# A change to a kernel

A Trainium2 kernel in raw Bass. Each change is traced through the code before it is run; then its result is given, and at the end why.

## The inputs

From the reference program:

~~~python
kernel_name = 'mk_hybrid_d2_jaxref_r8_8602c6'
~~~

The reference program's inputs, by name, type and shape:

~~~text
L0_attn_a_x: float32 [1, 2048, 128]
L0_attn_a_Wq: float32 [128, 512]
L0_attn_a_Wk: float32 [128, 512]
L0_attn_a_Wv: float32 [128, 128]
L0_attn_a_Wg: float32 [128, 128]
L0_attn_a_Wgk1: float32 [128, 16]
L0_attn_a_Wgk2: float32 [16, 512]
L0_attn_a_bgk2: float32 [512]
L0_attn_a_Wo: float32 [128, 128]
L0_attn_a_gnw: float32 [32]
L0_attn_b_Lambda: float32 [64]
L0_attn_b_log_dt: float32 [1]
L0_attn_b_B: float32 [64, 128]
L0_attn_b_C: float32 [128, 64]
L0_attn_b_D: float32 [128]
L0_ffn_w1_w: float32 [512, 128]
L0_ffn_w1_s: float32 [512]
L0_ffn_w2_w: float32 [512, 128]
L0_ffn_w2_s: float32 [512]
L0_ffn_h1_w: float32 [512, 512]
L0_ffn_h1_s: float32 [512]
L0_ffn_h2_w: float32 [512, 512]
L0_ffn_h2_s: float32 [512]
L0_ffn_w3_w: float32 [128, 512]
L0_ffn_w3_s: float32 [128]
L1_attn_a_W_dkv: float32 [128, 32]
L1_attn_a_W_uk: float32 [32, 512]
L1_attn_a_W_uv: float32 [32, 512]
L1_attn_a_W_dq: float32 [128, 64]
L1_attn_a_W_uq: float32 [64, 512]
L1_attn_a_W_qr: float32 [64, 256]
L1_attn_a_W_kr: float32 [128, 32]
L1_attn_a_W_out: float32 [512, 128]
L1_attn_a_idx_wq: float32 [128, 256]
L1_attn_a_idx_wk: float32 [128, 64]
L1_attn_a_idx_w: float32 [4]
L1_attn_a_raw_delta: float32 [16]
L1_attn_b_W_q: float32 [128, 128]
L1_attn_b_b_q: float32 [128]
L1_attn_b_W_k: float32 [128, 128]
L1_attn_b_b_k: float32 [128]
L1_attn_b_W_v: float32 [128, 128]
L1_attn_b_b_v: float32 [128]
L1_attn_b_W_o: float32 [128, 128]
L1_attn_b_b_o: float32 [128]
L1_ffn_w_gate: int32 [384, 128]
L1_ffn_w_up: int32 [384, 128]
L1_ffn_w_down: int32 [128, 384]
~~~

## The kernel

This version passes the check below. Parts that the changes do not touch are left out, as marked.

~~~python
from contextlib import ExitStack
import numpy as np
import concourse.bass as bass
from concourse import mybir
F32 = mybir.dt.float32
F32R = mybir.dt.float32r
I32 = mybir.dt.int32
U32 = mybir.dt.uint32
ALU = mybir.AluOpType
ACT = mybir.ActivationFunctionType
P = 128
T = 2048
C = 512
# ... lines 14 to 16 left out
LN0 = 2
# ... lines 18 to 22 left out
KTOP, LW = 96, 64
# ... lines 24 to 30 left out
WIN = LW + GQ
# ... lines 32 to 39 left out
NM2 = HID2 // P
LH, LDK = 16, 8
INT_SCALE = float(np.float32(1.0 / 127.0))
def shape_tables():
# ... lines 44 to 46 left out
    t["center"] = (np.eye(P) - 1.0 / P).astype(f32)
# ... lines 48 to 59 left out
    half = DR // 2
# ... lines 61 to 77 left out
    first = np.broadcast_to(x < LW, (P, WIN))
    t["score_mask"] = np.where(np.concatenate([own, near], 1), 0, NEG).astype(f32)
    t["score_mask_first"] = np.where(np.concatenate([own, first], 1), 0, NEG).astype(f32)
# ... lines 81 to 89 left out
class Steps:
# ... lines 91 to 97 left out
    def did(self, ins):
        self.k += 1
        ins.then_inc(self.sem, 1)
        self.eng.wait_ge(self.sem, self.base + self.loop + self.k)
def hybrid_kernel(nc, d, out):
    with ExitStack() as ctx:
# ... lines 104 to 112 left out
        xn = sb("xn", [P, T])
# ... lines 114 to 117 left out
        ident, center, mean_col = (load(n) for n in ("ident", "center", "mean_col"))
# ... lines 119 to 146 left out
        def part(*shape, parts=P):
# ... lines 148 to 163 left out
        eG = [part(GH, P) for _ in range(2)]
        qg = [part(GH, P) for _ in range(2)]
        emG, kI, kIT, AT = (part(GH, P) for _ in range(4))
        assert at[0] == ARENA_0
        gWq, gWk, Wm = part(GH * GDK), part(GH * GDK), part(GH, GDK)
        zb = [part(GH, P) for _ in range(2)]
        decay = [part(GH, P) for _ in range(2)]
        cum = [part(GH, P) for _ in range(2)]
        og_sig = part(C)
        vt = [part(P) for _ in range(2)]
        S, S_in = [part(P) for _ in range(2)], part(P)
# ... lines 175 to 178 left out
        gate = part(T)
# ... lines 180 to 192 left out
        o_sq = [part(C) for _ in range(2)]
        o_cols = [part(C // P * GH, GDV) for _ in range(2)]
        at[0] = ARENA_0 + 18 * 512
        o_sd = part(2, C // P * GH)
# ... lines 197 to 240 left out
        i_gated, i_sq, i_sd, i_gate = over("int_gated", [NM2, C]), over("int_sq", [C]), over("int_sd", [C]), over("int_gate", [2, C // 2])
# ... lines 242 to 244 left out
        i_part, lk = over("int_part", [C // 2]), over("lin_keys", [4, P])
        KV_sb, lv = over("lin_keys_x_values", [2 * P]), over("lin_keys_values", [4, 2 * P])
        qf, lq, rd = (place(n, early_offset + 4 * a, shape) for n, a, shape in (
# ... lines 248 to 250 left out
        gate_f, up_f, down_f = (w[:].bitcast(F32) for w in (gate_w, up_w, down_w))
# ... lines 252 to 276 left out
        ln_centered, ln_squared, ln_var, ln_sd, ln_diag, ln_inv, ln_applied = (
            sem("ln_" + n) for n in ("centered", "squared", "var", "sd", "diagonal", "inverse_spread", "applied"))
        dve_step, act_step, pool_step = sem("dve_step"), sem("act_step"), sem("pool_step")
        LOADS = {
            s_tab: ["ident", "center", "mean_col", "ones", "cols", "Wgk1", "Wgk2"],
# ... lines 282 to 298 left out
        (f_w, f_x_hi, f_x, f_up, f_silu, f_gated, f_gated_hi, f_a, f_hid, f_gelu, f_gelu_hi, f_lo, f_down) = (
            sem("ffn_" + n) for n in (
                "weights_rounded", "x_hi", "x_split", "up", "silu", "gated", "gated_hi", "gated_split", "hidden",
                "gelu", "gelu_hi", "gelu_split", "down"))
# ... lines 303 to 312 left out
            sem("index_" + n) for n in ("scores", "relu", "first_head", "head_added", "picked", "permuted", "ready"))
        fixed_rows = sem("fixed_rows")
        gathered = [[sem(f"gathered{b}_{g}") for g in range(NG)] for b in range(2)]
        q_loaded, a_q = sem("queries_loaded"), sem("queries_regrouped")
        v_loaded = [sem(f"local_values_loaded{b}") for b in range(2)]
        (a_gt, a_gts, a_s, a_max, a_exp_s, a_pt, a_pts, a_pv, a_rsum, a_pn, a_otc, a_y, a_x) = (
            sem("attn_" + n) for n in (
                "rows_turned", "rows_rotated", "scores", "max", "probs", "probs_turned",
                "probs_copied", "values", "sum_inverted", "probs_normed", "out_copied", "projected",
                "added"))
        (l_q, l_qr, l_qf, l_W, l_m, l_mc, l_den, l_rd, l_qn, l_y) = (
            sem("lin_" + n) for n in (
                "q", "q_relu", "q_features", "weights_ready", "merged", "merged_copied", "den",
                "den_inverse", "q_normed", "projected"))
        e_up, e_sig, e_a, e_down, e_x, e_kv, e_lk, e_lv, e_KVs, e_KV = (
            sem("tail_" + n) for n in (
                "up", "gate", "gated", "down", "added", "kv", "keys", "values", "keys_x_values",
                "keys_x_values_added"))
        (n_w, n_x_hi, n_x, n_up, n_silu, n_gated, n_gated_hi, n_a, n_down) = (
            sem("int_" + n) for n in ("weights_ready", "x_hi", "x_split", "up", "silu", "gated", "gated_hi",
                                      "gated_split", "down"))
        stored = sem("stored")
        ATTN_LAG = 4
        PICK_SLOTS = NG * NT - 13
# ... lines 337 to 343 stand in the diff
        def pieces_at(s):
            return [(c, s - s0) for c, s0 in PIECE_SLOT.items() if 0 <= s - s0 < NPIECE]
        def piece_ends_at(s):
            return pieces_at(s - 1)
# ... lines 348 to 376 stand in the diff
            return KTOP if i == 0 else i * P + P - LW
        def index_units(i):
            W = index_width(i)
            return [(s0, min(C, W - s0), h) for s0 in range(0, W, C) for h in range(NIH)]
        UNITS_BEFORE = [sum(len(index_units(k)) for k in range(i)) for i in range(NT + 1)]
        N_ROUNDS = JG // 8
        def heads_added(u):
            return u - (u + NIH - 1) // NIH
        SUMS = [[((i, "sum", u), w + 60) for u, (_, w, _) in enumerate(index_units(i))] for i in range(NT)] + [[]]
        PICKS = [[((i, "mask", 0), 190)] +
                 [((i, what, r), index_width(i) + 60) for r in range(N_ROUNDS) for what in ("max", "index", "drop")
                  if (what, r) != ("drop", N_ROUNDS - 1)] +
                 [((i, "turn", 0), 100), ((i, "rows", 0), 100)] for i in range(NT)]
        def cost(todo):
            return sum(c for _, c in todo)
        def spread(todo, first, last):
            run, total = 0, cost(todo)
            for step, c in todo:
                SLOT_STEPS[int(first + (last - first) * run / total) + (step[1] == "rows")].append(step)
                run += c
        SLOT_STEPS = [[] for _ in range(SLOTS)]
        spread(SUMS[FRONT], 0, 1)
        start, per_slot = 1, (cost(sum(SUMS[FRONT + 1:] + PICKS[FRONT:], []))) / (PICK_SLOTS - 1)
# ... lines 400 to 411 left out
        def regroups(s):
            i, at_ = divmod(s - ATTN_LAG, NG)
# ... lines 414 to 425 left out
        LNT, X_LIN = 4 * L_INT0, 4 * L_TOPK + 4
        LNF = LNT + 2 * len(GROUP_TILES)
        NORMS = ((L_GLA, 0), (L_GLA, 1), (L_FFN0, 0), (L_FFN0, 1), (L_SSM, 0), (L_FFN1, 0), (L_SSM, 1), (L_FFN1, 1),
                 (L_TOPK, 0), (L_TOPK, 1))
        SVC_ACT = {0: ("center", 2), 1: ("columns", 2), 2: ("gate", 1), 3: ("center", 3), 4: ("columns", 3),
                   5: ("squares", 0), 6: ("gate", 2), 8: ("center", 4), 9: ("columns", 4), 10: ("squares", 1),
                   11: ("gate", 3), 12: ("squares", 2), 13: ("center", 5), 14: ("columns", 5)}
# ... lines 433 to 442 left out
        def _(sp):
# ... lines 444 to 519 left out
            for s in range(SLOTS):
# ... lines 521 to 532 left out
                i, at_ = divmod(s - ATTN_LAG, NG)
# ... lines 534 to 545 left out
        def _(pool):
            steps = Steps(pool, pool_step)
# ... lines 548 to 550 left out
            def gla():
                def out_gate(c):
                    pool.wait_ge(g_gs, c + 1)
                    pool.tensor_tensor(chunk(gate, c), chunk(gate, c), og_sig, ALU.mult).then_inc(g_gate, 1)
# ... lines 555 to 563 left out
            def x_round(R, which=(0, 1)):
                k, r = HALVES[R]
                for u in which:
                    pool.wait_ge(ln_applied, LN0 + norm_index(k, r) + u + 1)
                    if R > 0:
                        pool.wait_ge(f_up, 8 * R)
                    pool.tensor_copy(x_hi[:, u, :], xn[:, (2 * r + u) * C:(2 * r + u + 1) * C]).then_inc(f_x_hi, 1)
# ... lines 571 to 606 left out
        def _(pe):
            def mm(out_, lhsT, rhs, start=True, stop=True, **kw):
                return pe.matmul(out_, lhsT, rhs, start=start, stop=stop, **kw)
            def norm_center(k, r, which=(0, 1)):
                for u in which:
                    n = norm_index(k, r) + u
                    pe.wait_ge(x_ready, n + 1)
                    pe.wait_ge(ln_applied, LN0 + n - 1)
                    mm(bank[4 + u], center[:], chunk(x, 2 * r + u)).then_inc(ln_centered, 1)
            def norm_var(k, r, which=(0, 1)):
                for u in which:
                    pe.wait_ge(ln_squared, norm_index(k, r) + u + 1)
                    mm(bank[6 + u], ones[:], chunk(xn, 2 * r + u)).then_inc(ln_var, 1)
            def center_chunk(n, o_):
                pe.wait_ge(x_ready, n + 1)
                mm(o_, center[:], chunk(x, n % 4)).then_inc(ln_centered, 1)
# ... lines 623 to 644 left out
            def gla():
                def merge_gates():
                    strip = P // GH
                    for h in range(GH):
                        rows_ = slice(h * strip, (h + 1) * strip)
                        mm(bank[h][:, 0:P], Wgk1[rows_, :], Wgk2[rows_, :], tile_position=(h * strip, 0)).then_inc(t_wm, 1)
                def logits(m, o_):
                    pe.wait_ge(ln_applied, LN0 + m * P // C + 1)
                    for h in range(GH):
                        last = mm(o_[:, h * P:h * P + P], Wm[:, h, :], xn[:, m * P:(m + 1) * P])
                    last.then_inc(g_z, 1)
                def out_gate(c, o_):
                    mm(o_, gWg[:], chunk(xn, c)).then_inc(g_og, 1)
                def keys(n):
                    tokens = xn[:, n * P:(n + 1) * P]
# ... lines 660 to 662 left out
                    mm(bank[2][:, 0:P], tokens, gWv[:]).then_inc(g_v, 1)
                    for h in range(GH):
                        last = mm(bank[1][:, h * P:h * P + P], gWk[:, h * GDK:(h + 1) * GDK], tokens)
                    last.then_inc(g_proj, 1)
                def queries(n):
                    tokens = xn[:, n * P:(n + 1) * P]
# ... lines 669 to 671 left out
                    for h in range(GH):
                        last = mm(bank[0][:, h * P:h * P + P], gWq[:, h * GDK:(h + 1) * GDK], tokens)
                    last.then_inc(g_proj, 1)
                def act_service_read(i):
                    name, c = SVC_ACT.get(i, ("", 0))
                    if name == "center":
# ... lines 678 to 684 left out
                def act_service(i):
                    name, c = SVC_ACT.get(i, ("", 0))
                    if name == "center":
# ... lines 688 to 694 left out
                def dve_service_read(i):
                    name, c = SVC_DVE.get(i, ("", 0))
                    if name == "spread":
                        pe.wait_ge(ln_applied, LN0 + c + 1)
# ... lines 699 to 710 left out
                def tile(i, u):
# ... lines 712 to 730 left out
                    if i == 0:
                        pe.wait_ge(g_ogx, 1)
                        pe.wait_ge(ln_applied, LN0 + 2)
# ... lines 734 to 746 left out
                    for h in range(GH):
                        mm(bank[3][GDV * h:GDV * h + GDV, 0:P], vt[u][:, GDV * h:GDV * h + GDV], AT[:, h, :],
                           stop=False, tile_position=(0, GDV * h), skip_group_check=True)
                    for half in range(2):
# ... lines 751 to 755 left out
                        for h in range(GH):
                            last = mm(bank[3][GDV * h:GDV * h + GDV, lo_:hi_], S[half][:, GDV * h:GDV * h + GDV],
                                      qg[u][:, h, lo_:hi_], start=False, stop=True, tile_position=(0, GDV * h),
                                      skip_group_check=True)
# ... lines 760 to 772 left out
                pe.wait_ge(ln_applied, LN0 + 1)
# ... lines 774 to 778 left out
            def ffn_up(R, j):
                u, m = divmod(j, NM)
# ... lines 781 to 796 left out
            def ffn_half(R):
# ... lines 798 to 855 left out
                if R < 3:
                    k, r = HALVES[R + 1]
                    for u in range(2):
                        ffn_up(R + 1, u)
                        pe.wait_ge(ln_applied, LN0 + norm_index(k, r) + u + 1)
# ... lines 861 to 868 left out
            def ssm_in(r):
                pe.wait_ge(s_ssm, N_SSM)
                for u in range(2):
                    pe.wait_ge(ln_applied, LN0 + norm_index(L_SSM, r) + u + 1)
                    mm(bank[4 + u][0:64, :], sBT[:], chunk(xn, 2 * r + u)).then_inc(ss_u, 1)
# ... lines 874 to 876 left out
            def merge_weights():
                pe.wait_ge(t_w, 64)
                pe.wait_ge(ln_applied, LN0 + norm_index(L_TOPK, 0) + 2)
# ... lines 880 to 898 left out
            def piece(c, k):
                name, o_, tokens = PIECES[k], piece_bank(c, k), xn[:, c * C:(c + 1) * C]
                if c < FRONT:
                    if NPIECE * c + k >= 4:
                        bank_released(*divmod(NPIECE * c + k - 4, NPIECE))
# ... lines 904 to 907 left out
                if name == "ik":
                    pe.wait_ge(ln_applied, LN0 + 4 * L_TOPK + c + 1)
                    last = mm(o_, Wik[:], tokens)
                elif name[:2] == "iq":
                    h = int(name[2])
                    last = mm(o_, Wiq[:, h * P:(h + 1) * P], tokens)
                elif name == "cq":
                    last = mm(o_[0:DCQ, :], Wdq[:], tokens)
                elif name == "raw":
                    last = mm(o_[0:ROW, :], Wkeys[:], tokens)
# ... lines 918 to 931 left out
            def topk_front():
# ... lines 933 to 939 left out
                pe.wait_ge(ln_applied, LN0 + 4 * L_TOPK + 4)
# ... lines 941 to 967 left out
            def index_turn(i):
# ... lines 969 to 973 left out
                for tq in range(4):
                    last = mm(turned_rows[JG * tq:JG * tq + JG, :], idx_f, ident[:, tq:P:4],
                              tile_position=(0, JG * tq), skip_group_check=True)
# ... lines 977 to 1010 left out
            def values(n):
# ... lines 1012 to 1017 left out
                mm(o_, Vloc[b][:, g, :], PTl[n % 2], True, False, skip_group_check=True)
                for j in range(4):
                    last = mm(o_[:, j * w:(j + 1) * w], G[b][:, g * 4 + j, 2 * DR:ROW],
                              PTg[n % 2][:, j * w:(j + 1) * w], False, True, skip_group_check=True)
                last.then_inc(a_pv, 1)
            def out_project(i):
                pe.wait_ge(a_otc, NG * (i + 1))
                for h in range(NH):
                    last = mm(score_bank(NG * i + NG - 1)[:, 3 * P:4 * P], Muv[:, h, :], OT[i % 2][:, h, :], h == 0, h == NH - 1,
                              skip_group_check=True)
# ... lines 1028 to 1053 left out
            def tail_released(g, k):
                (name, n), L = TAIL[g][k], 2 * g + TAIL[g][k][1]
                if name == "center":
                    pe.wait_ge(ln_applied, LN0 + LNT + L + 1)
                elif name == "var":
                    pe.wait_ge(ln_sd, LNT + L + 1)
                elif name == "unit":
                    pe.wait_ge(e_a, UNITS_OF[g] + n + 1)
                elif name == "down":
                    pe.wait_ge(e_x, g + 1)
                elif name == "kv":
                    pe.wait_ge(e_lv, KV_OF[g] + n + 1)
                elif name == "lq":
                    pe.wait_ge(l_qr, n + 1)
                else:
                    pe.wait_ge(e_KV, g + 1)
            def tail_step(g, k):
                (name, n), o_, L = TAIL[g][k], tail_bank(g, k), 2 * g + TAIL[g][k][1]
                tokens = tail_tokens(g, name, n)
                W, before = tokens.stop - tokens.start, TAIL_STEPS.index((g, k)) - 2
                if g == LASTG:
                    if k >= 4:
                        tail_released(g, k - 4)
                elif before >= 0:
                    tail_released(*TAIL_STEPS[before])
                else:
                    bank_released(NCH - 1, NPIECE + before)
                if name == "center":
                    if n == 0:
                        pe.wait_ge(a_x, sum(GROUP_TILES[g]))
                    else:
                        pe.wait_ge(e_x, g + 1)
                    mm(o_[:, 0:W], center[:], x[:, tokens]).then_inc(ln_centered, 1)
                elif name == "var":
# ... lines 1088 to 1108 stand in the diff
                    last.then_inc(e_kv, 1)
                elif name == "lq":
                    pe.wait_ge(ln_applied, LN0 + LNT + 2 * n + 2)
                    mm(o_, lWqT[:], xn[:, tokens]).then_inc(l_q, 1)
                else:
                    if g == LASTG:
                        pe.wait_ge(e_KV, NCH - 1)
                        mm(o_[:, 0:2 * P], ident[:], KV_sb, True, False, skip_group_check=True)
                    pe.wait_ge(e_lk, KV_OF[g] + 2)
                    for j in range(4):
                        for o2, w_, r_ in ((o_[:, 0:P], lv[:, j, P:2 * P], lk[:, j, :]), (o_[:, P:2 * P], lk[:, j, :], ones[:])):
                            last = mm(o2, w_, r_, g != LASTG and j == 0, j == 3, skip_group_check=True)
                    last.then_inc(e_KVs, 1)
            def last_chunk():
                pe.wait_ge(a_x, NT)
# ... lines 1124 to 1131 stand in the diff
                mm(bank[4], lWqT[:], xn[:, (NCH - 1) * C:NCH * C]).then_inc(l_q, 1)
            def last_stages():
                def den(c):
                    pe.wait_ge(l_qf, c + 1)
                    mm(bank[c], KVm[:, 1, :], chunk(qf, c)).then_inc(l_den, 1)
                def merge():
                    pe.wait_ge(l_qr, NCH)
                    mm(bank[4][:, 0:P], KVm[:, 0, :], lWoT[:]).then_inc(l_m, 1)
                def project(c):
                    if c == 0:
                        pe.wait_ge(l_mc, 1)
                    if c >= 2:
                        pe.wait_ge(x_ready, X_LIN + c - 1)
                    pe.wait_ge(l_qn, c + 1)
                    mm(bank[4 + c % 2], merged, chunk(qf, c)).then_inc(l_y, 1)
                def centered(c):
                    pe.wait_ge(x_ready, X_LIN + c + 1)
                    if c >= 2:
                        pe.wait_ge(l_rd, c - 1)
                    mm(bank[(6, 7, 0, 1)[c]], center[:], chunk(x, c)).then_inc(ln_centered, 1)
                def variance(c):
                    pe.wait_ge(ln_squared, LNF + c + 1)
                    if c < 2:
# ... lines 1155 to 1158 left out
                def unit(j):
                    c, m = divmod(j, NM2)
                    if j == 0:
                        pe.wait_ge(x_ready, X_LIN + NCH)
                    elif j == 1:
                        pe.wait_ge(ln_applied, LN0 + LNF + 2)
# ... lines 1165 to 1172 left out
                def down(c):
                    if c < 2:
                        pe.wait_ge(ln_applied, LN0 + LNF + c + 3)
                    else:
                        pe.wait_ge(x_ready, X_LIN + NCH + c - 1)
                    for kk in range(NM2):
                        pe.wait_ge(n_a, NM2 * c + kk + 1)
                        w, at_ = down_w[:, kk * P:kk * P + P], c % 2 * NM2 + kk
                        mm(bank[c % 2], w, a_hi[:, at_, :], kk == 0, False)
                        last = mm(bank[c % 2], w, a_lo[:, at_, :], False, kk == NM2 - 1)
# ... lines 1183 to 1199 left out
                unit(0)
                variance(3)
                for j in range(1, NCH * NM2):
                    unit(j)
                    if j % NM2 == 1 and j > NM2:
                        down(j // NM2 - 1)
                down(NCH - 1)
# ... lines 1207 to 1216 left out
        def _(act):
            steps = Steps(act, act_step)
            fn = nc.scalar.activation
            def center_square(n, o_):
# ... lines 1221 to 1223 left out
                fn(chunk(xn, n % 4), o_, ACT.Copy)
                fn(sq[:, n % 2, :], o_, ACT.Square).then_inc(ln_squared, 1)
            def inverse_columns(n, o_):
# ... lines 1227 to 1229 left out
                steps.did(fn(sd_col[:, n % 2, :], o_[:, 0:C // P], ACT.Ln, bias=eps_col))
                fn(sd_col[:, n % 2, :], sd_col[:, n % 2, :], ACT.Exp, scale=-0.5).then_inc(ln_sd, 1)
            def gla_rms(c, o_):
# ... lines 1233 to 1235 left out
                steps.did(fn(o_sd[:, c % 2, :], o_[:, 0:C // P * GH], ACT.Ln, bias=eps_col))
                fn(o_sd[:, c % 2, :], o_sd[:, c % 2, :], ACT.Exp, scale=-0.5).then_inc(g_rms, 1)
# ... lines 1238 to 1240 left out
            def gla_square(i):
                c, j = divmod(i, C // P)
# ... lines 1243 to 1246 left out
            def gla():
                def gate_log(m):
# ... lines 1249 to 1251 left out
                    steps.did(fn(decay[m % 2], zb[m % 2], ACT.Abs))
                    steps.did(fn(decay[m % 2], decay[m % 2], ACT.Exp, scale=-1.0))
                    fn(decay[m % 2], decay[m % 2], ACT.Ln, bias=one_col).then_inc(g_ln, 1)
                def out_gate(c, o_):
# ... lines 1256 to 1259 left out
                    fn(og_sig, o_, ACT.Exp, scale=-1.0).then_inc(g_ogx, 1)
                    act.wait_ge(g_ogx, c + 1)
                    steps.did(fn(og_sig, og_sig, ACT.Ln, bias=one_col))
                    fn(og_sig, og_sig, ACT.Exp, scale=-1.0).then_inc(g_gs, 1)
                def prepare(n, u):
# ... lines 1265 to 1268 left out
                    fn(eG[u], cum[u], ACT.Exp, scale=1.0 / 16)
                    fn(emG, cum[u], ACT.Exp, scale=-1.0 / 16).then_inc(g_exp, 1)
# ... lines 1271 to 1273 left out
                def service(i):
                    name, c = SVC_ACT.get(i, ("", 0))
                    if name == "center":
# ... lines 1277 to 1310 left out
            def norm_square(k, r, which=(0, 1)):
                for u in which:
                    act.wait_ge(ln_centered, norm_index(k, r) + u + 1)
                    fn(chunk(xn, 2 * r + u), bank[4 + u], ACT.Square).then_inc(ln_squared, 1)
            def norm_spread(k, r, which=(0, 1)):
                if (k, r) != (L_TOPK, 1) and which != (0,):
                    act.preload_act_table_set("natural_log_exp_and_others")
                for u in which:
                    act.wait_ge(ln_var, norm_index(k, r) + u + 1)
                    own = chunk(xn, 2 * r + u)
                    steps.did(fn(own, bank[6 + u], ACT.Ln, scale=1.0 / P, bias=eps_col))
                    fn(own, own, ACT.Exp, scale=-0.5).then_inc(ln_sd, 1)
            def ffn_half(R):
                for j in range(2 * NM):
# ... lines 1325 to 1327 left out
                    fn(f_silu_sb[:, j % 2, :], bank[2 * (j % 2)], ACT.Silu, scale=w1s[:, j % NM:j % NM + 1])\
# ... lines 1329 to 1338 left out
                if R == 0:
                    act.wait_ge(s_ssm, N_SSM)
                    fn(a_exp, lam[:], ACT.Exp)
                    fn(a_dt, log_dt[:], ACT.Exp).then_inc(ss_a, 1)
                    act.wait_ge(ss_a, 2)
                    fn(a_dec, a_neg, ACT.Exp, scale=-1.0).then_inc(ss_a, 1)
                act.preload_act_table_set("gelu_and_others")
                for q in range(4 * NM):
# ... lines 1347 to 1352 left out
                    fn(f_full[:, q % 4, :], bank[m], ACT.Gelu, scale=sc[:, m:m + 1]).then_inc(f_gelu, 1)
# ... lines 1354 to 1374 left out
            def piece(c, k):
                name, o_ = PIECES[k], piece_bank(c, k)
                at_, ring = slice(c * C, (c + 1) * C), slice(c % 2 * C, c % 2 * C + C)
# ... lines 1378 to 1388 left out
                elif name == "raw":
# ... lines 1390 to 1392 left out
                    steps.did(fn(raw[0:2 * DR, :], o_[0:2 * DR, :], ACT.Abs))
                elif name[:2] == "qp":
                    if name == "qp0":
                        act.wait_ge(t_rot, 4 * c)
                    steps.did(fn(mu[:, int(name[2]), :], o_, ACT.Abs))
# ... lines 1398 to 1406 left out
            def piece_exp(c, k):
                if softplus_of(c, k):
                    a = softplus_of(c, k)[0]
                    steps.did(fn(a, a, ACT.Exp, scale=-1.0))
# ... lines 1411 to 1440 left out
            def index_relu(i, k):
# ... lines 1442 to 1447 left out
                if h == 0:
# ... lines 1449 to 1451 left out
                    fn(I_s[:, i % 2, s0:s0 + w], relu[:, 0, 0:w], ACT.Copy, scale=iw[:, 0:1]).then_inc(i_first, 1)
# ... lines 1453 to 1462 left out
            def probs(n):
# ... lines 1464 to 1466 left out
                fn(Pr[n % 2], Sm[n % 2], ACT.Exp, scale=-1.0, bias=least[:, n % 2:n % 2 + 1],
                   accum_out=ssum[:, n % 2:n % 2 + 1]).then_inc(a_exp_s, 1)
            def probs_norm(n):
                b = n % 2
                act.wait_ge(a_exp_s, n + 1)
                steps.did(fn(rsum[:, b:b + 1], ssum[:, b:b + 1], ACT.Ln))
                fn(rsum[:, b:b + 1], rsum[:, b:b + 1], ACT.Exp, scale=-1.0).then_inc(a_rsum, 1)
                act.wait_ge(a_rsum, n + 1)
                fn(Pr[n % 2], Pr[n % 2], ACT.Copy, scale=rsum[:, n % 2:n % 2 + 1]).then_inc(a_pn, 1)
# ... lines 1476 to 1489 left out
            def topk():
# ... lines 1491 to 1516 left out
                        tail_gate(c, k)
                act.wait_ge(t_store_l, STORES_L * NCH)
                steps.leave(steps.k, 1)
            def tail_step(g, k):
                (name, n), o_, L = TAIL[g][k], tail_bank(g, k), 2 * g + TAIL[g][k][1]
                tokens = tail_tokens(g, name, n)
                W = tokens.stop - tokens.start
                if name == "center":
                    act.wait_ge(ln_centered, LNT + L + 1)
                    if L == 0:
                        act.wait_ge(t_rot, 4 * NCH)
                        act.wait_ge(t_store_q, STORES_Q * NCH)
                        act.wait_ge(t_store_g, STORES_Q * NCH)
                    else:
                        act.wait_ge(ln_var, LNT + L)
                    fn(i_sq[:, 0:W], o_[:, 0:W], ACT.Square).then_inc(ln_squared, 1)
                elif name == "var":
                    act.wait_ge(ln_var, LNT + L + 1)
                    if L >= 1:
                        act.wait_ge(ln_applied, LN0 + LNT + L)
                    steps.did(fn(i_sd[:, 0:W], o_[:, 0:W], ACT.Ln, scale=1.0 / P, bias=eps_col))
                    fn(i_sd[:, 0:W], i_sd[:, 0:W], ACT.Exp, scale=-0.5).then_inc(ln_sd, 1)
                elif name == "unit":
                    U = UNITS_OF[g] + n
# ... lines 1541 to 1556 stand in the diff
                if c >= 2:
                    act.wait_ge(l_qf, c - 1)
                fn(lq[:, c % 2, :], o_, ACT.Relu, bias=lbq[:]).then_inc(l_qr, 1)
            def last_chunk():
                for k in range(len(FINAL)):
                    tail_step(LASTG, k)
                    tail_log(LASTG, k)
                    tail_gate(LASTG, k)
                lin_queries(NCH - 1, bank[4])
            def last_stages():
                def den_inverse(c):
                    act.wait_ge(l_den, c + 1)
                    steps.did(fn(rd[:, c, :], bank[c], ACT.Ln, bias=eps_lin_col))
                    fn(rd[:, c, :], rd[:, c, :], ACT.Exp, scale=-1.0).then_inc(l_rd, 1)
                def square(c):
                    act.wait_ge(ln_centered, LNF + c + 1)
                    if c >= 2:
                        act.wait_ge(ln_var, LNF + c - 1)
                    fn(f_sq[:, c % 2, :], bank[(6, 7, 0, 1)[c]], ACT.Square).then_inc(ln_squared, 1)
                def spread_inverse(c):
                    act.wait_ge(ln_var, LNF + c + 1)
                    if c >= 2:
                        act.wait_ge(ln_applied, LN0 + LNF + c - 1)
                    steps.did(fn(f_sd[:, c % 2, :], bank[2 + c % 2], ACT.Ln, scale=1.0 / P, bias=eps_col))
                    fn(f_sd[:, c % 2, :], f_sd[:, c % 2, :], ACT.Exp, scale=-0.5).then_inc(ln_sd, 1)
                def x_round(c):
                    act.wait_ge(ln_applied, LN0 + LNF + c + 1)
                    if c >= 2:
                        act.wait_ge(n_up, NM2 * (c - 1))
                    fn(x_hi[:, c % 2, :], chunk(xn, c), ACT.Copy).then_inc(n_x_hi, 1)
                def gated_round(j):
                    c, m = divmod(j, NM2)
# ... lines 1589 to 1591 left out
                    fn(a_hi[:, c % 2 * NM2 + m, :], f_full[:, j % 4, :], ACT.Copy).then_inc(n_gated_hi, 1)
# ... lines 1593 to 1607 left out
                for j in range(NCH * NM2):
# ... lines 1609 to 1611 left out
                    fn(f_silu_sb[:, j % 2, :], bank[4 + 2 * (j % 2)], ACT.Silu, scale=INT_SCALE).then_inc(n_silu, 1)
                    if j >= 1:
                        gated_round(j - 1)
                    if j in (NM2, 2 * NM2):
                        x_round(j // NM2 + 1)
                gated_round(NCH * NM2 - 1)
# ... lines 1618 to 1621 left out
            steps.leave(steps.k, 1)
# ... lines 1623 to 1627 left out
        def _(dve):
            v = nc.vector
            steps = Steps(dve, dve_step)
            def diagonal(n):
# ... lines 1632 to 1634 left out
                v.tensor_tensor(inv_diag[:, n % 2, :].rearrange("p (j t) -> p j t", t=P),
                                ident[:].unsqueeze(1).to_broadcast([P, C // P, P]),
                                sd_col[:, n % 2, :].unsqueeze(2).to_broadcast([P, C // P, P]), ALU.mult)\
                    .then_inc(ln_diag, 1)
            def apply_inverse(n, o_):
                dve.wait_ge(ln_inv, n + 1)
                v.tensor_tensor(chunk(xn, n % 4), chunk(xn, n % 4), o_, ALU.mult).then_inc(ln_applied, 1)
            def gla_normed(c, o_):
                dve.wait_ge(g_ort, c + 1)
                v.tensor_tensor(chunk(oT, c), chunk(oT, c), o_, ALU.mult).then_inc(g_on, 1)
# ... lines 1645 to 1647 left out
            def gla_read_out(n):
                dve.wait_ge(g_osq, n + 1)
                dve.wait_ge(g_gate, n * P // C + 1)
                tokens = slice(n * P, (n + 1) * P)
                v.scalar_tensor_tensor(oT[:, tokens], bank[3][:, 0:P], gnw[:], gate[:, tokens], ALU.mult, ALU.mult)\
# ... lines 1653 to 1655 left out
            def gla():
# ... lines 1657 to 1660 left out
                def cumulate(m):
                    dve.wait_ge(g_ln, m + 1)
                    steps.did(v.scalar_tensor_tensor(decay[m % 2], zb[m % 2], 0.0, decay[m % 2], ALU.min, ALU.subtract))
                    if m >= 2:
                        dve.wait_ge(g_exp, m - 1)
                    v.tensor_tensor_scan(cum[m % 2].rearrange("p h t -> p (h t)"), scan_keep[:],
                                         decay[m % 2].rearrange("p h t -> p (h t)"), 0.0, ALU.mult, ALU.add).then_inc(g_G, 1)
                def scale_k(n):
                    dve.wait_ge(g_exp, n + 1)
                    dve.wait_ge(g_proj, 2 * n + 1)
                    v.tensor_tensor(kI, heads(bank[1]), emG, ALU.mult).then_inc(g_qk, 1)
                def scale_q(n, u):
                    dve.wait_ge(g_proj, 2 * n + 2)
                    v.scalar_tensor_tensor(qg[u], heads(bank[0]), GDK ** -0.5, eG[u], ALU.mult, ALU.mult)\
# ... lines 1675 to 1683 left out
                def tile(i, u):
# ... lines 1685 to 1687 left out
                    v.tensor_tensor(AT, heads(bank[5]), gla_mask[:].unsqueeze(1).to_broadcast([P, GH, P]),
                                    ALU.mult).then_inc(g_AT, 1)
# ... lines 1690 to 1696 left out
                    for half in range(2):
# ... lines 1698 to 1700 left out
                        steps.did(v.tensor_tensor(S_in, S[half], bank[6 + half][:, 0:P], ALU.add))
# ... lines 1702 to 1704 left out
                        v.tensor_tensor(heads(S[1 - half]), heads(S_in),
                                        eG[u][:, :, end:end + 1].to_broadcast([P, GH, GDV]), ALU.mult)\
# ... lines 1707 to 1735 left out
            def norm_apply(k, r, which=(0, 1)):
                for u in which:
                    dve.wait_ge(ln_sd, norm_index(k, r) + u + 1)
                    own = chunk(xn, 2 * r + u)
                    v.tensor_tensor(own, bank[4 + u], own, ALU.mult).then_inc(ln_applied, 1)
            def x_rest(R, which=(0, 1)):
                for u in which:
                    c = 2 * (R % 2) + u
                    dve.wait_ge(f_x_hi, 2 * R + u + 1)
                    v.tensor_tensor(x_lo[:, u, :], chunk(xn, c), x_hi[:, u, :], ALU.subtract).then_inc(f_x, 1)
# ... lines 1746 to 1751 left out
            def ffn_half(R):
# ... lines 1753 to 1755 left out
                for j in range(2 * NM):
# ... lines 1757 to 1762 left out
                    v.scalar_tensor_tensor(f_full[:, j % 4, :], bank[2 * (j % 2) + 1], w2s[:, m:m + 1],
                                           f_silu_sb[:, j % 2, :], ALU.mult, ALU.mult).then_inc(f_gated, 1)
# ... lines 1765 to 1804 left out
            def add_down(R, u):
                c = 2 * (R % 2) + u
                dve.wait_ge(f_down, 2 * R + u + 1)
                v.scalar_tensor_tensor(chunk(x, c), bank[6 + u], w3s[:], chunk(x, c), ALU.mult, ALU.add).then_inc(x_ready, 1)
            def ssm_decay():
                dve.wait_ge(ss_a, 1)
                v.tensor_tensor(a_neg, a_exp, a_dt, ALU.mult).then_inc(ss_a, 1)
                steps.did(v.memset(keep, 1.0))
                dve.wait_ge(ss_a, 3)
                steps.did(v.tensor_scalar(keep, keep, a_dec, None, ALU.mult))
            def ssm_scan(c):
# ... lines 1816 to 1818 left out
                v.tensor_tensor_scan(chunk(states, c), keep, bank[4 + c % 2][0:64, :],
                                     states[:, c * C - 1:c * C] if c else 0.0, ALU.mult, ALU.add).then_inc(ss_x, 1)
            def ssm_direct(c):
                steps.did(v.scalar_tensor_tensor(chunk(x, c), chunk(xn, c), sD[:], chunk(x, c), ALU.mult, ALU.add))
# ... lines 1823 to 1825 left out
            def piece_end(c, k):
                name, o_ = PIECES[k], piece_bank(c, k)
                at_, ring = slice(c * C, (c + 1) * C), slice(c % 2 * C, c % 2 * C + C)
# ... lines 1829 to 1843 left out
            def keys_rotate(c):
                at_ = slice(c * C, (c + 1) * C)
                dve.wait_ge(t_rawd, c + 1)
                dve.wait_ge(t_krope, 16 * (c + 1))
                v.tensor_tensor(KL[0:2 * DR, at_], raw[0:2 * DR, :], key_rope, ALU.mult).then_inc(t_kl, 1)
            def queries_rotate(c, half):
                which, b = divmod(half, 2)
# ... lines 1851 to 1857 left out
                v.tensor_tensor(rot_tmp[:, 0, :], mu[:, 0, :], f0, ALU.mult)
                steps.did(v.tensor_tensor(rot_tmp[:, 1, :], mu[:, 1, :], f1, ALU.mult))
                v.tensor_tensor(rot[:, half, :], rot_tmp[:, 0, :], rot_tmp[:, 1, :], op).then_inc(t_rot, 1)
                dve.wait_ge(t_rot, 4 * c + half + 1)
            def topk_front():
# ... lines 1863 to 1890 left out
                steps.leave(steps.k, 1)
            def pick(i, what, k):
                W = index_width(i)
                sc = I_s[:, i % 2, 0:W]
                best = top8[:, 8 * (k % N_ROUNDS):8 * (k % N_ROUNDS) + 8]
                if what == "sum":
# ... lines 1897 to 1906 left out
                    v.scalar_tensor_tensor(s_, r_, iw[:, h:h + 1], s_, ALU.mult, ALU.add).then_inc(i_used, 1)
                elif what == "mask":
                    dve.wait_ge(i_used, heads_added(UNITS_BEFORE[i + 1]))
                    if i == 0:
                        steps.did(v.tensor_tensor(sc, sc, index_mask_first[:], ALU.add))
                    else:
                        steps.did(v.tensor_tensor(sc[:, W - P:W], sc[:, W - P:W], index_mask[:], ALU.add))
                elif what == "max":
                    steps.did(v.max(best, sc))
                elif what == "index":
                    steps.did(v.max_index(idx_u[:, 8 * k:8 * k + 8], best, sc))
                elif what == "drop":
                    steps.did(v.match_replace(sc, best, sc, TAKEN))
# ... lines 1920 to 1927 left out
            def rows_rotate(n):
# ... lines 1929 to 1931 left out
                v.tensor_tensor(GT[n % 2].rearrange("r (j p) -> r j p", j=4), bank[2][0:ROW, :].rearrange("r (j p) -> r j p", j=4),
                                rank_rope[:].unsqueeze(1).to_broadcast([ROW, 4, P]), ALU.mult).then_inc(a_gts, 1)
            def row_max(n):
# ... lines 1935 to 1940 left out
                v.tensor_tensor_reduce(out=Sm[b], in0=score_bank(n)[:, 0:KEYS], in1=mask[:], scale=-SCALE,
# ... lines 1942 to 1947 left out
            def topk():
# ... lines 1949 to 1952 left out
                    if 0 <= n - 3 < GROUPS and (n - 3) % NG == NG - 1:
                        add_tile((n - 3) // NG)
                    todo = list(SLOT_STEPS[s])
                    while todo and todo[0][1] != "sum":
                        pick(*todo.pop(0))
                    if 0 <= n < GROUPS:
                        row_max(n)
                    for step in todo:
                        pick(*step)
                    for c, k in piece_ends_at(s):
                        piece_end(c, k)
                        if PIECES[k] == "qp0":
                            keys_rotate(c)
                    for c, half in turns_at(s):
                        queries_rotate(c, half)
                    for c, k in tail_at(s - 1):
                        tail_step(c, k)
                steps.leave(steps.k, 1)
            def tail_step(g, k):
                (name, n), o_, L = TAIL[g][k], tail_bank(g, k), 2 * g + TAIL[g][k][1]
                tokens = tail_tokens(g, name, n)
                W = tokens.stop - tokens.start
                if name == "var":
# ... lines 1976 to 1990 stand in the diff
                    v.scalar_tensor_tensor(x[:, tokens], o_[:, 0:W], INT_SCALE, x[:, tokens], ALU.mult, ALU.add).then_inc(e_x, 1)
                elif name == "kv":
                    K = KV_OF[g] + n
                    dve.wait_ge(e_kv, K + 1)
                    dve.wait_ge(e_KVs, K // 2)
                    both = lv[:, 2 * n:2 * n + 2, :]
                    v.tensor_tensor(both, o_.rearrange("p (j a) -> p j a", j=2), lbkv[:].unsqueeze(1).to_broadcast([P, 2, 2 * P]),
                                    ALU.add).then_inc(e_lv, 1)
                    dve.wait_ge(e_lv, K + 1)
                    for j in range(2):
                        at_ = tokens.start // P + j
                        last = v.tensor_scalar(lk[:, 2 * n + j, :], lv[:, 2 * n + j, 0:P], 0.0, decay_col[:, at_:at_ + 1],
                                               ALU.max, ALU.mult)
                    last.then_inc(e_lk, 1)
                elif name == "KV" and g < LASTG:
                    dve.wait_ge(e_KVs, g + 1)
                    if g == 0:
                        v.tensor_copy(KV_sb, o_[:, 0:2 * P]).then_inc(e_KV, 1)
                    else:
                        dve.wait_ge(e_KV, g)
                        v.tensor_tensor(KV_sb, KV_sb, o_[:, 0:2 * P], ALU.add).then_inc(e_KV, 1)
                elif name == "lq":
                    lin_queries(n)
            def lin_queries(c):
# ... lines 2015 to 2017 left out
                v.tensor_tensor(qf[:, c * C:(c + 1) * C], lq[:, c % 2, :], decay_row[:, c * C:(c + 1) * C],
                                ALU.mult).then_inc(l_qf, 1)
            def last_chunk():
                for k in range(len(FINAL)):
                    tail_step(LASTG, k)
                dve.wait_ge(e_KVs, NCH)
                v.tensor_tensor(KVm, tail_bank(LASTG, len(FINAL) - 1)[:, 0:2 * P].rearrange("p (a e) -> p a e", a=2),
                                same_head[:].unsqueeze(1).to_broadcast([P, 2, P]), ALU.mult).then_inc(l_W, 1)
                lin_queries(NCH - 1)
            def last_stages():
                def q_norm(c):
                    dve.wait_ge(l_rd, c + 1)
                    v.tensor_tensor(chunk(qf, c), chunk(qf, c), rd[:, c, :], ALU.mult).then_inc(l_qn, 1)
# ... lines 2031 to 2034 left out
                def normalize(c):
                    dve.wait_ge(ln_sd, LNF + c + 1)
                    v.tensor_tensor(chunk(xn, c), bank[(6, 7, 0, 1)[c]], f_sd[:, c % 2, :], ALU.mult).then_inc(ln_applied, 1)
                def x_rest(c):
                    dve.wait_ge(n_x_hi, c + 1)
                    v.tensor_tensor(x_lo[:, c % 2, :], chunk(xn, c), x_hi[:, c % 2, :], ALU.subtract).then_inc(n_x, 1)
                def gated_rest(j):
                    c, m = divmod(j, NM2)
                    dve.wait_ge(n_gated_hi, j + 1)
                    at_ = c % 2 * NM2 + m
                    v.tensor_tensor(a_lo[:, at_, :], f_full[:, j % 4, :], a_hi[:, at_, :], ALU.subtract).then_inc(n_a, 1)
                def add_down(c):
                    dve.wait_ge(n_down, c + 1)
                    v.scalar_tensor_tensor(chunk(x, c), bank[c % 2], INT_SCALE, chunk(x, c), ALU.mult, ALU.add)\
# ... lines 2049 to 2063 left out
                for j in range(NCH * NM2):
# ... lines 2065 to 2067 left out
                    v.scalar_tensor_tensor(f_full[:, j % 4, :], bank[5 + 2 * (j % 2)], INT_SCALE, f_silu_sb[:, j % 2, :],
                                           ALU.mult, ALU.mult).then_inc(n_gated, 1)
                    if j >= 1:
                        gated_rest(j - 1)
                    if j in (NM2, 2 * NM2):
                        x_rest(j // NM2 + 1)
                    if j % NM2 == 2 and j > NM2:
                        add_down(j // NM2 - 1)
                gated_rest(NCH * NM2 - 1)
                add_down(NCH - 1)
            v.engine_nop().then_inc(ln_applied, LN0)
# ... lines 2079 to 2083 left out
            steps.leave(steps.k, 1)
# ... lines 2085 to 2112 left out
    half = DR // 2
# ... lines 2114 to 2143 left out
~~~

## The check

Each version is built for the chip and then run in the instruction-level simulator with its race detector on. The run must end, and the outputs must be finite and agree with the reference within bounds. A version can fail by a data race, a semaphore race, a deadlock, NaN or inf, wrong values, a read of memory that it has not written, or a refusal by the build. The simulator fills memory that was never written with NaN and refuses most reads of bytes that still belong to an earlier tile.

## Change 1, to the kernel above

~~~diff
--- before.py
+++ after.py
@@ -337,7 +337,7 @@
         SLOTS = NG * NT + ATTN_LAG + 4
         PIECES = ("ik", "iq0", "iq1", "iq2", "iq3", "cq", "raw", "qp0", "qp1", "rows", "ql0", "ql1")
         NPIECE = len(PIECES)
-        TAIL_SLOT = {0: 52, 1: 75, 2: 103, 3: 122}
+        TAIL_SLOT = {0: 52, 1: 75, 2: 103, 3: 122, 4: 129}
         PIECE_SLOT = {2: 5, 3: 30}
         def piece_bank(c, k):
             return bank[(NPIECE * c + k) % 4] if c < FRONT else bank[(3, 5)[k % 2]]
@@ -348,29 +348,33 @@
         def turns_at(s):
             return [(c, s - s0 - NPIECE) for c, s0 in PIECE_SLOT.items() if 0 <= s - s0 - NPIECE < 4]
         UNITS, HALF = 2 * NM2, C // 2
-        GROUP_TILES = ((0, 4), (4, 4), (8, 4), (12, 2), (14, 2))
+        GROUP_TILES = ((0, 4), (4, 4), (8, 4), (12, 2), (14, 1), (15, 1))
         LASTG = len(GROUP_TILES) - 1
         WHOLE = (("center", 0), ("var", 0), *(("unit", u) for u in range(UNITS)), ("down", 0), ("center", 1), ("var", 1),
                  ("kv", 0), ("kv", 1), ("KV", 0))
-        NEXT = (("center", 0), ("var", 0), ("unit", 0), ("unit", 1), ("unit", 2), ("lq", 0), ("down", 0), ("lq", 1),
-                ("center", 1), ("var", 1), ("lq", 2))
-        FINAL = (("kv", 0), ("center", 0), ("var", 0), ("unit", 0), ("unit", 1), ("unit", 2), ("down", 0), ("center", 1),
-                 ("var", 1), ("kv", 1), ("KV", 0))
-        TAIL = (WHOLE, WHOLE, WHOLE, NEXT, FINAL)
-        TAIL_AT = ((0, 1, 3, 4, 5, 6, 7, 8, 10, 12, 13, 15, 16, 18),) * 3 + ((0, 1, 3, 4, 5, 6, 7, 8, 9, 10, 12),)
+        ONCE = (("center", 0), ("var", 0), *(("unit", u) for u in range(NM2)))
+        NEXT = (*ONCE, ("lq", 0), ("down", 0), ("center", 1), ("var", 1))
+        THEN = (*ONCE, ("lq", 1), ("down", 0), ("lq", 2), ("center", 1), ("var", 1))
+        FINAL = (("kv", 0), *ONCE, ("down", 0), ("center", 1), ("var", 1), ("kv", 1), ("KV", 0))
+        TAIL = (WHOLE, WHOLE, WHOLE, NEXT, THEN, FINAL)
+        TAIL_AT = ((0, 1, 3, 4, 5, 6, 7, 8, 10, 12, 13, 15, 16, 18),) * 3 + ((0, 1, 2, 3, 4, 5, 5, 6, 6), (0, 1, 2, 3, 4, 5, 5, 6, 6, 6))
         TAIL_STEPS = [(g, k) for g, todo in enumerate(TAIL) for k in range(len(todo))]
-        UNITS_OF = (0, UNITS, 2 * UNITS, 3 * UNITS, 3 * UNITS + NM2)
-        KV_OF = (0, 2, 4, None, 6)
+        UNITS_OF = (0, UNITS, 2 * UNITS, 3 * UNITS, 3 * UNITS + NM2, 3 * UNITS + 2 * NM2)
+        KV_OF = (0, 2, 4, None, None, 6)
         def tail_at(s):
             return [(g, k) for g, s0 in TAIL_SLOT.items() for k, at_ in enumerate(TAIL_AT[g]) if s == s0 + at_]
         def tail_bank(g, k):
             return bank[k % 4] if g == LASTG else bank[(3, 5)[TAIL_STEPS.index((g, k)) % 2]]
+        def unit_at(g, n):
+            W = GROUP_TILES[g][1] * P
+            m, part = divmod(n, max(W // HALF, 1))
+            return m, slice(part * HALF, part * HALF + min(W, HALF)), min(W, HALF)
         def tail_tokens(g, name, n):
             t0, nt = GROUP_TILES[g]
             if name == "lq":
                 return slice(n * C, (n + 1) * C)
             if name == "kv":
-                first = (LASTG - 1 if g == LASTG else g)
+                first = (LASTG - 2 if g == LASTG else g)
                 t0, nt = GROUP_TILES[first][0] + 2 * n, 2
             return slice(t0 * P, (t0 + nt) * P)
         def index_width(i):
@@ -1088,21 +1092,21 @@
                     pe.wait_ge(ln_squared, LNT + L + 1)
                     mm(o_[:, 0:W], ones[:], i_sq[:, 0:W]).then_inc(ln_var, 1)
                 elif name == "unit":
-                    m, half = divmod(n, W // HALF)
-                    some = xn[:, tokens.start + half * HALF:tokens.start + (half + 1) * HALF]
+                    m, part_, w = unit_at(g, n)
+                    some = xn[:, tokens.start + part_.start:tokens.start + part_.stop]
                     if n == 0:
                         pe.wait_ge(n_w, 3)
                         pe.wait_ge(ln_applied, LN0 + LNT + 2 * g + 1)
-                    mm(o_[:, 0:HALF], gate_f[:, m * P:m * P + P], some, skip_group_check=True)
-                    mm(o_[:, HALF:C], up_f[:, m * P:m * P + P], some, skip_group_check=True).then_inc(e_up, 1)
+                    mm(o_[:, 0:w], gate_f[:, m * P:m * P + P], some, skip_group_check=True)
+                    mm(o_[:, HALF:HALF + w], up_f[:, m * P:m * P + P], some, skip_group_check=True).then_inc(e_up, 1)
                 elif name == "down":
-                    pe.wait_ge(e_a, UNITS_OF[g] + NM2 * W // HALF)
+                    pe.wait_ge(e_a, UNITS_OF[g] + NM2 * max(W // HALF, 1))
                     for kk in range(NM2):
                         last = mm(o_[:, 0:W], down_f[:, kk * P:kk * P + P], i_gated[:, kk, 0:W], kk == 0, kk == NM2 - 1)
                     last.then_inc(e_down, 1)
                 elif name == "kv":
                     pe.wait_ge(s_lin, N_LIN)
-                    pe.wait_ge(ln_applied, LN0 + LNT + 2 * (g - 1 if (g, n) == (LASTG, 0) else g) + 2)
+                    pe.wait_ge(ln_applied, LN0 + LNT + 2 * (g - 2 if (g, n) == (LASTG, 0) else g) + 2)
                     for j in range(2):
                         last = mm(o_[:, 2 * P * j:2 * P * (j + 1)], xn[:, tokens.start + j * P:tokens.start + (j + 1) * P],
                                   lWkvT[:], skip_group_check=True)
@@ -1124,8 +1128,8 @@
                 pe.wait_ge(a_gts, GROUPS)
                 pe.wait_ge(i_relu, UNITS_BEFORE[NT])
                 pe.wait_ge(i_idx, NT)
-                tail_released(LASTG - 1, len(NEXT) - 2)
-                tail_released(LASTG - 1, len(NEXT) - 1)
+                tail_released(LASTG - 1, len(THEN) - 2)
+                tail_released(LASTG - 1, len(THEN) - 1)
                 for k in range(len(FINAL)):
                     tail_step(LASTG, k)
                 pe.wait_ge(ln_applied, LN0 + LNT + 2 * LASTG + 2)
@@ -1541,16 +1545,17 @@
                     act.wait_ge(e_up, U + 1)
                     if U >= 2:
                         act.wait_ge(e_a, U - 1)
-                    steps.did(fn(i_gate[:, n % 2, :], o_[:, 0:HALF], ACT.Exp, scale=-INT_SCALE))
+                    w = unit_at(g, n)[2]
+                    steps.did(fn(i_gate[:, n % 2, 0:w], o_[:, 0:w], ACT.Exp, scale=-INT_SCALE))
                 elif name == "lq":
                     lin_queries(n, o_)
             def tail_log(g, k):
                 if TAIL[g][k][0] == "unit":
-                    e = i_gate[:, TAIL[g][k][1] % 2, :]
+                    e = i_gate[:, TAIL[g][k][1] % 2, 0:unit_at(g, TAIL[g][k][1])[2]]
                     steps.did(fn(e, e, ACT.Ln, bias=one_col))
             def tail_gate(g, k):
                 if TAIL[g][k][0] == "unit":
-                    e = i_gate[:, TAIL[g][k][1] % 2, :]
+                    e = i_gate[:, TAIL[g][k][1] % 2, 0:unit_at(g, TAIL[g][k][1])[2]]
                     fn(e, e, ACT.Exp, scale=-1.0).then_inc(e_sig, 1)
             def lin_queries(c, o_):
                 act.wait_ge(l_q, c + 1)
@@ -1976,15 +1981,15 @@
                     dve.wait_ge(ln_sd, LNT + L + 1)
                     v.tensor_tensor(xn[:, tokens], tail_bank(g, k - 1)[:, 0:W], i_sd[:, 0:W], ALU.mult).then_inc(ln_applied, 1)
                 elif name == "unit":
-                    m, half = divmod(n, W // HALF)
+                    m, part_, w = unit_at(g, n)
                     dve.wait_ge(e_sig, UNITS_OF[g] + n + 1)
                     if n == 0:
                         dve.wait_ge(e_down, g)
                     if n >= 1:
                         dve.wait_ge(e_a, UNITS_OF[g] + n)
-                    e = i_gate[:, n % 2, :]
-                    steps.did(v.scalar_tensor_tensor(i_part, o_[:, 0:HALF], INT_SCALE, e, ALU.mult, ALU.mult))
-                    v.scalar_tensor_tensor(i_gated[:, m, half * HALF:(half + 1) * HALF], o_[:, HALF:C], INT_SCALE, i_part,
+                    e = i_gate[:, n % 2, 0:w]
+                    steps.did(v.scalar_tensor_tensor(i_part[:, 0:w], o_[:, 0:w], INT_SCALE, e, ALU.mult, ALU.mult))
+                    v.scalar_tensor_tensor(i_gated[:, m, part_], o_[:, HALF:HALF + w], INT_SCALE, i_part[:, 0:w],
                                            ALU.mult, ALU.mult).then_inc(e_a, 1)
                 elif name == "down":
                     dve.wait_ge(e_down, g + 1)
~~~

### Trace

1. The hunks, in diff order.
   - Slot tables: `TAIL_SLOT` gains `4: 129`.
   - `GROUP_TILES` splits `(14, 2)` into `(14, 1), (15, 1)`, so LASTG goes from 4 to 5. New ONCE/NEXT/THEN/FINAL, `TAIL_AT`, `UNITS_OF`, `KV_OF`; new `unit_at`; the `kv` tokens move to `LASTG - 2`.
   - PE `unit`, `down`, `kv`: widths, the e_a target and the ln_applied target.
   - PE `last_chunk`: releases of THEN's last two steps.
   - ACT `unit`, `tail_log`, `tail_gate`: i_gate cut to w.
   - DVE `unit`: i_part, i_gate and i_gated cut to w.

2. Table lengths. Old NEXT had units 0, 1, 2 at W = 256, so NM2 = 3 and UNITS = 6. ONCE has 5 entries, NEXT 9, THEN 10. The `TAIL_AT` rows have 9 and 10 entries. FINAL has 1 + 5 + 3 + 2 = 11 steps in the old order. `UNITS_OF` is 0, 6, 12, 18, 21, 24, which matches 6, 6, 6, 3, 3, 3 units. The lengths close.

3. Does `unit_at` keep the old shapes? For W = 512, `divmod(n, 2)` gives parts 0:256 and 256:512 with w = 256, as before. For W = 256 the divisor is 1, part 0:256. For W = 128, `max(0, 1)` gives 1, so part is 0:128 and w = 128. PE writes `o_[:, 0:w]` and `o_[:, HALF:HALF + w]`; ACT and DVE read exactly those columns. `down` reads `i_gated[:, kk, 0:W]` with W = 128, which the three units wrote. No unwritten byte is read. The operands remain fp32 tiles at 4-byte starts, and 512 columns fill one bank, the limit the Trainium skill's PSUM page gives for one matmul.

4. Keys and values in FINAL. With LASTG = 5, `first` = 3, t0 = 12 + 2n: n = 0 covers tiles 12 and 13, n = 1 covers 14 and 15. The `kv` 0 wait is 2·3 + 2, both norms of group 3. The `kv` 1 wait is 2·5 + 2; group 4's norms precede that on the same counter. `KV_OF[5]` = 6 continues from groups 0 to 2, and the KV seed waits `e_KV, NCH - 1` = 3, one from each of those groups. This closes.

5. Is i_gate reused too early across groups? Unit U = 20 (group 3, n = 2) uses slot 0, and U = 21 (group 4, n = 0) uses slot 0 too, while ACT waits only `e_a, U - 1` = 20. But ACT first waits `e_up, U + 1` = 22. PE reaches that matmul after group 3's `down`, which waits `UNITS_OF[g] + NM2 * max(...)` = 21 on e_a, so DVE's read for U = 20 is over. The same holds at U = 24, where group 4's `down` waits 24. i_part and i_gated are reused after `dve.wait_ge(e_down, g)`. Closed by the `down` wait.

6. Banks. Tail steps alternate banks 3 and 5; groups 0 to 2 have 42 steps, so group 3 holds indices 42 to 50 and group 4 holds 51 to 60. Each step waits for release of the step two before it. A center's bank is released by ln_applied, the DVE read that uses `tail_bank(g, k-1)`; a var's by ln_sd; a unit's by e_a; a down's by e_x; an lq's by l_qr. In `last_chunk`, THEN's last two are center 1 and var 1, so the waits are ln_applied LN0 + LNT + 10 and ln_sd LNT + 10. Both banks are free before FINAL reuses bank 3. No conflict.

7. lq order. lq0 is in group 3, lq1 and lq2 in group 4, lq3 in `last_chunk`. For c = 2 ACT waits l_qf ≥ 1, and for c = 3 it waits l_qf ≥ 2. DVE lq steps follow the same order, so the ring `c % 2` holds.

8. Starts. tq, JG and the rank_rope shapes give 16 queries per group, so NG = 8 and SLOTS = 128 + 8 = 136. Taking n = s − 4 on DVE, add_tile(13) is at slot 118 and add_tile(14) at 126, before slots 122 and 129. PE's center waits a_x ≥ 14, 15 and 16 (in `last_chunk`), which matches `sum(GROUP_TILES[g])`. Group 3 ends at slot 122 + 6 = 128, before 129, so TAIL_STEPS order is kept.

9. Does the last slot reach DVE? Group 4's final three steps are at 129 + 6 = 135, PE's last slot if its loop is `range(SLOTS)`. DVE runs `for c, k in tail_at(s - 1)`, so they need s = 136. The old last step was at 122 + 12 = 134, needing only 135. DVE's loop header lies in left-out lines 1949 to 1952. If it ends at SLOTS − 1, ln_applied stops at LN0 + LNT + 9 within the tail and `tail_released(LASTG - 1, len(THEN) - 2)` never passes, a hang. With one trip more it closes. The printed lines do not decide this.

10. Same-slot steps. center 1 and var 1 now share a slot, and unit 2 to down, down to center 1 and var 0 to unit 0 are one slot apart where they were two. PE at slot 124 (unit 0) waits ln_applied from DVE's trip 124, whose tail follows `row_max(120)`. This progresses if PE issues that slot's scores before its tail. For center 1 then var 1, PE issues center, ACT squares, PE issues var: acyclic if ACT serves the slot's tail without needing PE's next slot. DVE running one slot behind agrees with ACT serving the same slot. The PE and ACT loop orders are left out, so a cycle is neither shown nor excluded.

11. Counters after the tail. `LNF = LNT + 2 * len(GROUP_TILES)` grows to LNT + 12, and `last_stages` uses LNF throughout. `X_LIN` depends on L_TOPK, not on the groups; the tail's adds increment e_x. ACT's i_sq waits `ln_var, LNT + L` and its i_sd waits `ln_applied, LN0 + LNT + L`, both per L and so still right with 12 tail norms.

12. Weighing. Every printed shape, bank, ring and semaphore count closes. The remaining danger is a hang: first the DVE trip for slot 135 (step 9), then the tighter slot gaps (step 10). The cramming of three steps into offset 6 fits a table made to end on the last PE slot, which is consistent with a trailing DVE trip but does not prove one. The riskiest access among printed lines is i_gate slot 0 at U = 21, closed by PE's `down` wait on e_a. The forecast is a pass, with deadlock as the main alternative.

Verdict before the run: it passes the check (chance of passing: 60 in 100).

### Result

The version deadlocked.

~~~text
DeadlockException: Deadlock detected!
simulate(): machine quiescent with 5 timeline(s) still parked — deadlock:
  Core 0: DVE waits for PE, PE waits for DVE.
  The program has branches, so an instruction said to be still to come may never run.
  Core 0: DVE is stuck at I-15513 (EventSemaphore, just before kernel.py:2002): tail_kv (Sem241) is 6 and must be >= 7. PE I-8381 (Matmult, kernel.py:613) would add 1, but comes 3 instructions after I-8378, where PE is stuck; 1 more instruction would add to it.
  Core 0: PE is stuck at I-8378 (EventSemaphore, just before kernel.py:613): ln_applied (Sem115) is 31 and must be >= 32. DVE I-15519 (TensorTensor, kernel.py:1982) would add 1, but comes 4 instructions after I-15513, where DVE is stuck; 5 more instructions would add to it.
  Core 0: SP is stuck at I-15662 (FusedRegOps, just before kernel.py:547): x_ready (Sem108) is 20 and must be >= 25. DVE I-15554 (TensorScalarPtr, kernel.py:2038) would add 1, but comes 24 instructions after I-15513, where DVE is stuck; 7 more instructions would add to it.
  Core 0: ACT is stuck at I-12467 (EventSemaphore, just before kernel.py:1536): ln_centered (Sem109) is 30 and must be >= 31. PE I-8383 (Matmult, kernel.py:613) would add 1, but comes 4 instructions after I-8378, where PE is stuck; 5 more instructions would add to it.
  Core 0: PL is stuck at I-15659 (EventSemaphore, just after kernel.py:602): barrier_Pool_Activation_PE_DVE_SP_gather (Sem96) is 0 and must be >= 4. SP I-15656 (Drain) would add 1, but comes 5 instructions after I-15662, where SP is stuck; 3 more instructions would add to it.
~~~

## Trying a fix

Step 9 found this fault. DVE is already at `e_kv` 7, FINAL's `kv` 0, while PE's `ln_applied` stands at 31 and needs 32, LN0 + LNT + 10, for THEN's `center` 1. Steps at slot 135 need no later than slot 134; compressing the `TAIL_AT` row supplies it.

~~~diff
--- before.py
+++ after.py
@@ -358,5 +358,5 @@
         FINAL = (("kv", 0), *ONCE, ("down", 0), ("center", 1), ("var", 1), ("kv", 1), ("KV", 0))
         TAIL = (WHOLE, WHOLE, WHOLE, NEXT, THEN, FINAL)
-        TAIL_AT = ((0, 1, 3, 4, 5, 6, 7, 8, 10, 12, 13, 15, 16, 18),) * 3 + ((0, 1, 2, 3, 4, 5, 5, 6, 6), (0, 1, 2, 3, 4, 5, 5, 6, 6, 6))
+        TAIL_AT = ((0, 1, 3, 4, 5, 6, 7, 8, 10, 12, 13, 15, 16, 18),) * 3 + ((0, 1, 2, 3, 4, 5, 5, 6, 6), (0, 0, 1, 2, 3, 4, 4, 5, 5, 5))
         TAIL_STEPS = [(g, k) for g, todo in enumerate(TAIL) for k in range(len(todo))]
         UNITS_OF = (0, UNITS, 2 * UNITS, 3 * UNITS, 3 * UNITS + NM2, 3 * UNITS + 2 * NM2)
~~~

Group 4 now ends at slot 134, so DVE's trip 135 applies `var` 1 and multiplies lq2. Every step that waits for a DVE tail still has one slot between. The new pairing, `center` 0 with `var` 0 at slot 129, repeats the pairing that group 3 completed at slot 128. The remaining risks are a left-out order around `add_tile(15)` at slot 134 and a race in the final group that the hang hid; a pass is likely. Chance of passing: 86 in 100.

The patched version passed the check.

The run confirms that all of group 4's tail now reaches DVE and that no second fault hid behind the hang; the patched version was not run on a chip. The patch cures the fault. It gives up the slot between `center` 0 and `var` 0. In the try, "DVE is already at `e_kv` 7" is to be read as the wait for 7: the count itself is 6. Giving DVE's loop one more trip instead would also need a `SLOT_STEPS` entry for s = 136 or a guard on `SLOT_STEPS[s]`.

## Why change 1 failed

DVE serves slot s one trip later, by `for c, k in tail_at(s - 1)`, and the same s indexes `SLOT_STEPS[s]`, built with SLOTS = 136 entries. So its last trip can be no later than 135, and its last tail slot no later than 134. DVE's loop header is left out, but the message bears this out: DVE already waits in `last_chunk` for FINAL's `kv` 0 while `ln_applied` stands at 31, one short of the 32 that group 4's `var` 1 would give. Before the change the last tail step stood exactly there, at 122 + 12. A chip would hang too: the code's increments are absent or stand behind the blocked wait (not run).

The trace in hindsight. Step 9 reached the exact place and named the wait that fails, then left it open with "The printed lines do not decide this." They pointed strongly one way: `todo = list(SLOT_STEPS[s])` stands in the same DVE loop, and `SLOT_STEPS = [[] for _ in range(SLOTS)]` makes no entry for s = 136, so the extra trip would fail at build unless a left-out line added one. The old table's end at 134, which the step noted, was a sign of that bound.

Step 12 said that every printed semaphore count closes, which is false for `ln_applied`: DVE never applies group 4's second norm. It then read the crowded offset 6 as a fit for a trailing trip and forecast a pass. Steps 4, 6, 7 and 11 closed their norm counts, releases and lq order as if DVE ran `("var", 1)` and `("lq", 2)` of group 4; it runs neither.

Step 8's arithmetic holds, though its source for NG = 8 was thin. Step 10's feared cycle within a slot is not what the message shows. The patched version keeps the one-slot gaps that step 10 doubted, puts one more pair of steps into one slot, and passes.

To carry over. When a slot table is extended, check its last slot against every engine's loop, above all one that serves it as `s - 1`. A list indexed by the same loop variable bounds the trips even if the loop header is not in view.
